# A change to a kernel

A Trainium2 kernel in raw Bass. Each change is traced through the code before it is run; then its result is given, and at the end why.

## The inputs

The reference program's inputs, by name, type and shape:

~~~text
L0_attn_hidden_states: float32 [1, 1024, 256]
L0_attn_q_proj_w: float32 [3072, 256]
L0_attn_kv_a_proj_w: float32 [128, 256]
L0_attn_kv_a_ln_w: float32 [64]
L0_attn_kv_b_proj_w: float32 [4096, 64]
L0_attn_o_proj_w: float32 [256, 2048]
L0_ffn_router_weight: float32 [64, 256]
L0_ffn_gate_up_proj: float32 [64, 256, 192]
L0_ffn_down_proj: float32 [64, 96, 256]
L1_attn_w_f: float32 [256, 256]
L1_attn_w_i: float32 [256, 256]
L1_attn_w_v: float32 [256, 256]
L1_attn_w_q: float32 [256, 256]
L1_attn_w_ro: float32 [256, 256]
L1_attn_w_aux: float32 [256, 256]
L1_attn_w_up: float32 [256, 256]
L1_attn_w_gate: float32 [256, 256]
L1_attn_w_down: float32 [256, 256]
L1_attn_init_state: float32 [256]
L1_ffn_router_w: float32 [256, 8]
L1_ffn_w1: float32 [8, 256, 1024]
L1_ffn_w2: float32 [8, 512, 256]
L1_ffn_w_gate: float32 [256, 1024]
L1_ffn_w_up: float32 [256, 1024]
L1_ffn_w_down: float32 [1024, 256]
~~~

## The kernel

This version passes the check below. Parts that the changes do not touch are left out, as marked.

~~~python
import concourse.bass as bass
from concourse import mybir
from contextlib import ExitStack
P = 128
T, HID = 1024, 256
TILES = T // P
HC = HID // P
HEADS, NOPE, ROPE, VDIM, RANK = 16, 128, 64, 128, 64
QDIM = NOPE + ROPE
PAIRS = HEADS // 2
LN_EPS, RMS_EPS = 1e-5, 1e-6
BANK = 512
MASKED = -1e30
E0, TOP0, CAP, I0 = 64, 8, 128, 96
SLOTS = E0 * CAP
ROW = HID + 2 * TOP0
E1, TOP1, I1, SH = 8, 2, 512, 1024
QUAD = 4
SETS = HEADS // QUAD
GROUPS = TILES * SETS
# ... lines 21 to 23 left out
BLOCKS = T * TOP1 // P + E1 - 1
ROWS_ZEROED = SLOTS // T
EARLY = TOP0 // 2
KEY = T * E0
IN_ADVANCE = 16
IDLE_START = 10
ZEROINGS = ROWS_ZEROED + -(-BLOCKS * P // (T // 2))
def build(nc, x, xT, wq, wq_ropeT, wkv_aT, kv_ln, wkv_b, woT, router0T, gate_up0, down0, w_in, init_state,
# ... lines 32 to 36 left out
    with ctx:
        def sb(name, shape, dt=f32):
            return ctx.enter_context(nc.sbuf_tensor(name, shape, dt))
        def sem(name):
            return ctx.enter_context(nc.semaphore(name))
        def carve(area):
            at = [0]
            def cut(*dims):
# ... lines 45 to 51 left out
                elif len(dims) == 3:
# ... lines 53 to 55 left out
        area1 = sb("area1", [P, HEADS * T])
        area2 = sb("area2", [P, 4 * HC * T])
        area3 = sb("area3", [P, 8192])
        area4 = sb("area4", [P, 6144])
        cutA2, cutA3, cutB4 = carve(area2), carve(area3), carve(area4)
        cutB3, cutC2, cutC3, cutD3, cutD4 = (carve(a) for a in (area3, area2, area3, area3, area4))
        ident = sb("ident", [P, P])
        ident_bf = sb("ident_bf", [P, P], bf16)
# ... lines 64 to 68 left out
        xT_in = cutA2(HC, T)
        sq = cutA2(TILES, RANK)
        keys = cutA2(TILES, P)
        xT_hi = sb("xT_hi", [P, HC, T], f32r)
        xT_lo = sb("xT_lo", [P, HC, T], f32r)
        wkv_a = cutA3(HC, P)
        lnw = sb("lnw", [P, RANK])
        wkb = cutA3(HEADS, RANK)
        wq_h = cutA3(2, HID)
        wv_h = cutA3(2, 2, RANK)
        wo_h = cutA3(2, HID)
        weff = cutA3(2, HC, P)
        weff_hi = sb("weff_hi", [P, 2, HC, P], f32r)
        weff_lo = sb("weff_lo", [P, 2, HC, P], f32r)
        wvo = cutA3(PAIRS * HID)
        ctxS, shares = cutA3(3, HID), cutA3(3, HID)
        qT = area1
        q_hi = sb("q_hi", [P, 2, P], f32r)
        q_lo = sb("q_lo", [P, 2, P], f32r)
        q_his = [q_hi[:]] + [weff_hi[:, u] for u in range(2)]
        q_los = [q_lo[:]] + [weff_lo[:, u] for u in range(2)]
# ... lines 90 to 92 left out
        kT_hi = sb("kT_hi", [P, T], f32r)
        kT_lo = sb("kT_lo", [P, T], f32r)
        neg_max = sb("neg_max", [P, 4])
        pT_hi = [xT_hi[:, 0, 0:BANK], xT_hi[:, 0, BANK:], xT_lo[:, 1, 0:BANK]]
        pT_lo = [xT_lo[:, 0, 0:BANK], xT_lo[:, 0, BANK:], xT_lo[:, 1, BANK:]]
        rsum = sb("rsum", [P, 3, QUAD])
        rinv = sb("rinv", [P, 3, QUAD])
        y = sb("y", [P, HID])
        sgd = sb("sgd", [P, 2, BANK])
        ctxT = sgd[:, 0, :]
        stats = sb("stats", [P, 6])
# ... lines 104 to 111 left out
        zero_rows = area4[:, 6144 - T:]
# ... lines 113 to 146 left out
        first_gu = cutC1(IN_ADVANCE * HC * 2 * I0).rearrange("p (e c n) -> p e c n", e=IN_ADVANCE, c=HC)
        first_dn = cutC1(IN_ADVANCE, HID)[0:I0]
# ... lines 149 to 166 left out
        cutE3 = carve(area3[:, TILES * HID + HC * T:])
        xd = carve(area3[:, TILES * HID:TILES * HID + HC * T])(2, HID)
# ... lines 169 to 172 left out
        iota_b = sb("iota_b", [P, BLOCKS])
# ... lines 174 to 188 left out
        own_cmp = sb("own_cmp", [P, BLOCKS, E1])
        owner = sb("owner", [P, BLOCKS])
        owner_i = sb("owner_i", [P, BLOCKS], i32)
        sl1 = sb("sl1", [P, TILES, TOP1])
        slot1 = sb("slot1", [P, TILES, TOP1], i32)
        weight1 = sb("weight1", [P, TILES, TOP1])
# ... lines 195 to 201 stand in the diff
        pT = [ctx.enter_context(nc.psum_tensor(f"probsT_ps{u}", [P, BANK], f32)) for u in range(2)]
        misc = ctx.enter_context(nc.psum_tensor("misc_ps", [P, BANK], f32))
        acc = ctx.enter_context(nc.psum_tensor("acc_ps", [P, BANK], f32))
        ctx_ps = misc
        def out_of(n):
            return seat_of("out", n)[:, 0:HID]
# ... lines 208 to 216 stand in the diff
            sem(n) for n in ("q_half", "q_split", "scores_ready", "max_ready", "probs_ready"))
        pT_ps, hi_done, lo_done, ctx_step, ctx_copied, rinv_done, out_ready, out_read = (
            sem(n) for n in ("pT_ps", "hi_done", "lo_done", "ctx_step", "ctx_copied", "rinv_done", "out_ready",
                             "out_read"))
        dve_w, dve_ln = sem("dve_w"), sem("dve_ln")
# ... lines 222 to 229 stand in the diff
        sent = [sem(f"sent0_{u}") for u in range(2)]
        last_sends = sem("last_sends")
        consts0, route_step, exp_ready, exp_done, winv_done = (
            sem(n) for n in ("consts0", "route_step", "exp_ready", "exp_done", "winv_done"))
        ld_gu = [sem(f"ld_gu{u}") for u in range(RING // 2)]
        ld_xe = [sem(f"ld_xe{u}") for u in range(RING // 2)]
        moved = [sem(f"moved{u}") for u in range(RING)]
        sent_last = moved[0:TOP0]
        ld_even_row = sem("ld_even_row")
        xeT_ps, xeT_done, gu_ready, silu_done, h_done, ye_ps, ye_done = (
            sem(n) for n in ("xeT_ps", "xeT_done", "gu_ready", "silu_done", "h_done", "ye_ps", "ye_done"))
        (ld_wc, combined, comb_step, x2_done, x2T_psd, x2T_done, fi_ready, vq_ready,
         ug_ready, gates_done, mid_step, z_done, r_done, lu_done, mix_ready, mix_read, x3_done) = (
            sem(n) for n in ("ld_wc", "combined", "comb_step", "x2_done", "x2T_psd",
                             "x2T_done", "fi_ready", "vq_ready", "ug_ready", "gates_done", "mid_step", "z_done",
                             "r_done", "lu_done", "mix_ready", "mix_read", "x3_done"))
        gath = [sem(f"gath{u}") for u in range(2)]
        gath_early = [sem(f"gath_early{u}") for u in range(2)]
        ld_first = sem("ld_first")
        early_summed, sum_step = sem("early_summed"), sem("sum_step")
        (ld_w1, ld_sh, ld_router1, x3T_ps, x3T_done, lg1_ready, d_step, ch1_done, pl1_ready, slots1_ready,
         sent1, tanh1, consts1, gs_ready, gs_silu, hs_done, sh_ready, sh_read, last_go) = (
            sem(n) for n in ("ld_w1", "ld_sh", "ld_router1", "x3T_ps", "x3T_done", "lg1_ready", "d_step",
                             "ch1_done", "pl1_ready", "slots1_ready", "sent1", "tanh1", "consts1", "gs_ready",
                             "gs_silu", "hs_done", "sh_ready", "sh_read", "last_go"))
        ld_w2 = [sem(f"ld_w2_{u}") for u in range(2)]
        ld_xd = [sem(f"ld_xd{u}") for u in range(2)]
        st_yd = [sem(f"st_yd{u}") for u in range(2)]
        (xdT_ps, xdT_half, xdT_done, w1_half, w1_split, w1_used, sgd_done, hd_done, hdT_ps, hdT_done, yd_ps, yd_done,
         final_step, result_done) = (
            sem(n) for n in ("xdT_ps", "xdT_half", "xdT_done", "w1_half", "w1_split", "w1_used", "sgd_done", "hd_done", "hdT_ps", "hdT_done", "yd_ps",
                             "yd_done", "final_step", "result_done"))
        st_out = [sem(f"st_out{u}") for u in range(2)]
        rec_ps = [[half[0], half[1], half[2]], [half[3], pT[0], pT[1]]]
        passed = sem("passed")
        root_done = sem("root_done")
        shw_half, shw_split, x3T_half, x3T_split = (sem(n) for n in ("shw_half", "shw_split", "x3T_half", "x3T_split"))
# ... lines 267 to 282 left out
        def await_weights(eng, e):
            if e < IN_ADVANCE:
                eng.wait_ge(ld_first, 8 * IN_ADVANCE)
            else:
                eng.wait_ge(ld_gu[e % RING // 2], 2 * turn(e - IN_ADVANCE, e % RING))
# ... lines 288 to 297 left out
        def blocks_two(eng, body):
# ... lines 299 to 303 left out
            body(BLOCKS - 1, 0)
        def w1_chunk(eng, i):
            e = eng.value_load(owner_i[0:1, bass.ds(i, 1)], min_val=0, max_val=E1 - 1)
            return [w1_s[:, bass.ds(e * (HC * 2 * I1) + (c * 2 * I1 + part * I1), I1)]
# ... lines 308 to 317 left out
        def tile_of(G):
            return G // SETS
        def blocks_to(G):
            q, g = divmod(G, SETS)
            return SETS * q * (q + 1) // 2 + g * (q + 1)
        def steps_at(G, place):
            if not 0 <= G < GROUPS:
# ... lines 325 to 328 left out
            return [blocks_to(G) + k for k in steps_at(G, place) if k <= tile_of(G)]
        route_places = {(2, 6): "rows", (3, 0): "logits", (3, 4): "place"}
# ... lines 331 to 337 stand in the diff
        for G in range(GROUPS + 1):
            for spot in range(8):
# ... lines 340 to 345 stand in the diff
        tenants += [(what, TILES - 1) for what in route_places.values()]
        def seat(what, n):
            return tenants.index((what, n))
        LENT = pT + [acc, half[3]] + half[0:3]
        long_rows = seat("block", blocks_to(SHORT // QUAD - 2))
        tail = seat("block", blocks_to(GROUPS - 1))
        def seats_in_turn():
            seats, at = [], 0
            for k in range(len(tenants)):
                banks_now = 4 if k < long_rows else 3 if k < tail else 7
                at = at % banks_now
                seats.append(at)
# ... lines 358 to 360 left out
        def seat_of(what, n):
            return LENT[seats[seat(what, n)]]
# ... lines 363 to 394 left out
        def _(sp):
            sp.dma_start(xT_in[:], xT.rearrange("(c p) t -> p c t", p=P)).then_inc(ld_xT, 16)
            sp.dma_start(wkv_a[:], wkv_aT.rearrange("(c p) n -> p c n", p=P)).then_inc(ld_kv, 16)
            sp.dma_start(wkb[:], wkv_b.rearrange("(h a p) r -> a p h r", a=2, p=P)[0]).then_inc(ld_head[0], 16)
            sp.dma_start(lnw[:], bass.AP(kv_ln.tensor, 0, [[0, P], [1, RANK]])).then_inc(ld_head[1], 16)
# ... lines 400 to 403 left out
            def load_head(h, u):
                sp.dma_start(wq_h[:, u, :], wq_v[0:P, h, :]).then_inc(ld_head[u], 16)
                sp.dma_start(weff[:, u, :, RANK:], wr_v[:, :, h, :]).then_inc(ld_head[u], 16)
                sp.dma_start(wv_h[:, u], wv_v[:, h, :].unsqueeze(1).broadcast_to([P, 2, RANK])).then_inc(ld_head[u], 16)
# ... lines 408 to 411 left out
            with sp.Fori(1, PAIRS) as j:
                for u in range(2):
                    sp.wait_ge(wvo_ps, 2 * j - 1 + u)
                    sp.wait_ge(weff_split, 2 * j - 1 + u)
                    for dst, src in ((wq_h[:, u, :], wq_v[0:P, bass.ds(2 * j + u, 1), :]),
                                     (weff[:, u, :, RANK:], wr_v[:, :, bass.ds(2 * j + u, 1), :]),
                                     (wv_h[:, u], wv_v[:, bass.ds(2 * j + u, 1), :].broadcast_to([P, 2, RANK])),
                                     (wo_h[:, u, :], wo_v[:, bass.ds(2 * j + u, 1), :])):
                        sp.dma_start(dst, src).then_inc(ld_head[u], 16)
            sp.dma_start(router0[:], router0T.rearrange("(c p) e -> p c e", p=P)).then_inc(ld_x, 16)
            sp.wait_ge(consts0, 1)
# ... lines 423 to 459 stand in the diff
                    sp.wait_ge(ye_ps, e + 2 - RING)
                sp.dma_start(gu_w[:, u:u + 2], gate_up0[:, bass.ds(e, 2)]).then_inc(ld_gu[u // 2], 16)
                sp.dma_start(dn_w[:, u:u + 2, :], down0[:, bass.ds(e, 2), :]).then_inc(ld_gu[u // 2], 16)
            def load_rows(e, u):
                if past(e, RING):
                    sp.wait_ge(xeT_ps, e + 2 - RING)
                    sp.wait_ge(home_done, e + 2 - RING)
# ... lines 467 to 474 stand in the diff
            sp.dma_start(router1_s[:], router1.rearrange("(c p) e -> p c e", p=P)).then_inc(ld_router1, 16)
            def load_w1(e):
                sp.dma_start(w1_s[:, e * HC * 2 * I1:(e + 1) * HC * 2 * I1].rearrange("p (c f) -> p c f", c=HC),
                             w1[e].rearrange("(c p) f -> p c f", p=P)).then_inc(ld_w1, 16)
            sp.wait_ge(pT_ps, blocks_to(GROUPS))
# ... lines 480 to 486 left out
            for e in range(RING, IN_ADVANCE + RING, 2):
                load_rows(e, e % RING)
                if e < 2 * RING:
                    load_weights(IN_ADVANCE + e - RING, e % RING)
            with sp.Fori(1 + IN_ADVANCE // RING, E0 // RING) as i:
# ... lines 492 to 494 left out
            homes_v = ye_d[SLOTS:, :].rearrange("(t p k) n -> t p (k n)", p=P, k=TOP0)
# ... lines 496 to 528 left out
            def load_block(i, u):
                if past(i, 2):
                    sp.wait_ge(xdT_ps, i - 1)
                sp.dma_start(xd[:, u, :], xd_v[:, bass.ds(i, 1), :]).then_inc(ld_xd[u], 16)
# ... lines 533 to 535 left out
            def load_w2(i, u):
# ... lines 537 to 540 left out
                sp.dma_start(w2_b[:, u:u + 1], w2[:, bass.ds(e, 1)]).then_inc(ld_w2[u], 16)
            def load_step(i, u):
                if before(i, BLOCKS - 1):
# ... lines 544 to 550 left out
            with sp.Fori(1, BLOCKS // 2) as i:
                for u in range(2):
                    load_step(2 * i + u, u)
            load_step(BLOCKS - 1, 0)
# ... lines 555 to 560 left out
        def _(pool):
            pool.memset(ident[:], 0.0).then_inc(made, 1)
            pool.memset(causal[:], 0.0).then_inc(made, 1)
            pool.memset(minus_half[:], -0.5).then_inc(made, 1)
            pool.wait_ge(made, 3)
            pool.affine_select(out=ident[:], in_=ident[:], compare_op=ALU.not_equal, fill=1.0, base=0,
                               pattern=[[-1, P]], channel_multiplier=1).then_inc(made, 1)
# ... lines 568 to 579 stand in the diff
                      allow_small_or_imprecise_dtypes=True).then_inc(consts0, 1)
            pool.wait_ge(consts0, 3)
            pool.tensor_scalar(by_expert, iota_e[:], 1.0 - KEY, float(E0 * KEY), ALU.mult, ALU.add).then_inc(consts0, 1)
            pool.iota(iota_b[:], pattern=[[1, BLOCKS]], base=0, channel_multiplier=0,
                      allow_small_or_imprecise_dtypes=True).then_inc(consts1, 1)
            pool.iota(iota_r[:], pattern=[[P, TILES]], base=0, channel_multiplier=0,
                      allow_small_or_imprecise_dtypes=True).then_inc(consts1, 1)
# ... lines 587 to 595 stand in the diff
            pool.tensor_tensor(rms[:], ms[:], minus_half[:], ALU.pow).then_inc(dve_step, 1)
            def split_q(m):
                qt, h = divmod(2 * m, HEADS)
                two = qT[:, h * T:(h + 2) * T].rearrange("p (h t) -> p h t", h=2)[:, :, qt * P:(qt + 1) * P]
# ... lines 600 to 603 left out
                pool.tensor_tensor(q_los[m % 3], two, q_his[m % 3].bitcast(f32), ALU.subtract).then_inc(q_split, 1)
            def rstd_of(k, s=0):
                pool.wait_ge(var_done, k + 1)
# ... lines 607 to 613 stand in the diff
                pool.wait_ge(exp_done, t + 1)
                pool.indirect_dma_start(xe_d, bass.IndirectOffsetOnAxis(send_i[:, t, k:k + 1], 0), x1_rows[:, t, :],
# ... lines 616 to 621 left out
            def pool_slot(G, i, n):
                if n % 2 == 0 and n // 2 + 3 < TILES * PAIRS:
                    split_q(n // 2 + 3)
                if i == 1:
                    for g in outs_at(G):
# ... lines 627 to 633 stand in the diff
                if SETS + 2 <= G < GROUPS and (G % SETS, i) == (2, 0):
                    rstd_of(tile_of(G) - 1)
# ... lines 636 to 640 left out
            def send_home(e, u):
                hold(pool, ye_done, e + 1)
                hold(pool, home_done, e + 2 - u % 2)
                pool.indirect_dma_start(ye_d, bass.IndirectOffsetOnAxis(home_i[:, u:u + 1], 0),
                                        ye[:, u, :], None).then_inc(moved[u], 16)
            pool.wait_ge(zeroed, 16 * ZEROINGS)
# ... lines 647 to 677 left out
            pool.wait_ge(st_yd[0], 16 * (BLOCKS - BLOCKS // 2))
            pool.wait_ge(st_yd[1], 16 * (BLOCKS // 2))
            for t in range(TILES):
                for k in range(TOP1):
                    pool.indirect_dma_start(last_rows[:, t, k, :], None, yd_d,
                                            bass.IndirectOffsetOnAxis(slot1[:, t, k:k + 1], 0)).then_inc(moved[t], 16)
# ... lines 684 to 686 left out
        def _(act):
# ... lines 688 to 690 left out
            def weff_copy(h, u):
                act.wait_ge(weff_ps, h + 1)
                act.copy(weff[:, u, :, 0:RANK],
                         pT[u][:, 0:HC * RANK].rearrange("p (c r) -> p c r", c=HC)).then_inc(weff_f32, 1)
            def q_copy(h, u):
                hold(act, qT_ps, h + 1)
                act.activation(qT[:, bass.ds(h * T, T)], banks[u][:], ACT.Copy,
# ... lines 698 to 701 left out
            with act.Fori(1, PAIRS) as j:
# ... lines 703 to 707 left out
            def exp_probs(n):
# ... lines 709 to 712 left out
                if row_before(n) >= 0:
                    act.wait_ge(pT_ps, blocks_to(row_before(n) // QUAD + 1))
                if n >= 3 * QUAD:
                    act.wait_ge(rinv_done, n // QUAD - 2)
                s, k = stat_of(n)
                act.activation(row_of(n)[:, 0:L], score_bank(n)[:, 0:L], ACT.Exp, bias=neg_max[:, n % 4:n % 4 + 1],
                               accum_out=rsum[:, s, k:k + 1]).then_inc(probs_ready, 1)
            def copy_hi(b):
                act.wait_ge(pT_ps, b + 1)
                if b >= 3:
                    act.wait_ge(ctx_step, b - 2)
                act.activation(pT_hi[b % 3], seat_of("block", b)[:], ACT.Copy).then_inc(hi_done, 1)
# ... lines 725 to 730 stand in the diff
                    act.wait_ge(logits_done, t)
                act.copy(x1T[:], seat_of("rows", t)[:, 0:HID].rearrange("p (c n) -> p c n", c=HC)).then_inc(x1T_done, 1)
            def exp_choices(t):
                act.wait_ge(exp_ready, t + 1)
                act.activation(exps[:, t, :], top_v[:, t, 1:], ACT.Exp, accum_out=wsum[:, t:t + 1]).then_inc(exp_done, 1)
            for n in range(AHEAD):
                exp_probs(n)
            def act_slot(G, i, n):
                for place in (2 * i, 2 * i + 1):
                    if route_at(G, place) == "rows":
# ... lines 741 to 746 stand in the diff
                    exp_probs(m)
                if SETS + 2 <= G < GROUPS and (G % SETS, i) == (3, 3):
# ... lines 749 to 756 left out
            def expert_out(e, u):
# ... lines 758 to 760 left out
                act.wait_ge(home_done, e + 2 - u % 2)
# ... lines 762 to 767 left out
            def copy_x2T(t, u):
                act.wait_ge(x2T_psd, t + 1)
                act.copy(x2T[:, u], x1T_ps_c).then_inc(x2T_done, 1)
                hold(act, x2_done, t + 1)
                act.activation(x1_flat[:, bass.ds(t * ROW, HID)], x2[:, u, :], ACT.Copy).then_inc(x2T_done, 1)
# ... lines 773 to 796 left out
            def round_weights(n):
# ... lines 798 to 800 left out
                for m, w in enumerate((sh_g, sh_u)):
                    act.copy(shw_hi[:, n % 2, m], w[:, :, k * P:(k + 1) * P]).then_inc(shw_half, 1)
# ... lines 803 to 808 left out
            for c in range(HC):
                act.wait_ge(x3T_ps, c + 1)
                act.copy(x3T[:, c, 0:BANK], half[2 * c]).then_inc(x3T_done, 1)
# ... lines 812 to 814 left out
            act.copy(x3T[:, 0, BANK:], half[1]).then_inc(x3T_done, 1)
# ... lines 816 to 834 left out
            def block_T(i, u):
# ... lines 836 to 838 left out
                act.copy(xdT_hi[:, u], x1T_ps_c).then_inc(xdT_half, 1)
            def round_w1(i, chunks, js):
                for j in js:
                    if past(i, 1):
                        act.wait_ge(w1_used, CHUNKS * (i - 1) + j + 1)
                    act.copy(w1_hi[j], chunks[j]).then_inc(w1_half, 1)
            def block_out(i, u):
# ... lines 846 to 848 left out
                act.copy(yd[:, u, :], acc[:, 0:HID]).then_inc(yd_done, 1)
                act.wait_ge(yd_done, i + 1)
                act.dma_start(yd_v[:, bass.ds(i, 1), :], yd[:, u, :]).then_inc(st_yd[u], 16)
# ... lines 852 to 863 left out
            def block_steps(i, u):
                ahead = before(i, BLOCKS - 2)
# ... lines 866 to 870 left out
                if before(i, BLOCKS - 1):
# ... lines 872 to 874 left out
                if not before(i, BLOCKS - 2):
                    if before(i, BLOCKS - 1):
                        act.wait_ge(w1_used, CHUNKS * BLOCKS)
                    round_weights(SC + i - (BLOCKS - 2))
# ... lines 879 to 881 left out
            with act.Fori(1, BLOCKS // 2 - 1) as i:
                for u in range(2):
                    block_steps(2 * i + u, u)
            for i in range(BLOCKS - 3, BLOCKS):
# ... lines 886 to 892 stand in the diff
        @block.vector
        def _(dve):
            dve.wait_ge(ld_xT, 16)
# ... lines 896 to 907 left out
            def wvo_copy(m):
                hold(dve, wvo_ps, 2 * m + 2)
                for b in range(2):
                    ins = dve.tensor_copy(wvo[b * RANK:(b + 1) * RANK, bass.ds(m * HID, HID)],
                                          misc[b * RANK:(b + 1) * RANK, b * HID:(b + 1) * HID])
# ... lines 913 to 917 left out
            dve.tensor_scalar(ms[:], ms[:], 1.0 / RANK, RMS_EPS, ALU.mult, ALU.add).then_inc(dve_step, 1)
            split_weff(0, 0, 0)
            split_weff(1, 1, 0)
            dve.tensor_copy(keys[:, :, RANK:], kv_ps[:, :, RANK:]).then_inc(keys_done, 1)
            dve.wait_ge(dve_step, 3)
            dve.wait_ge(ld_head[1], 16 + 64)
            for t in range(TILES):
                dve.scalar_tensor_tensor(keys[:, t, 0:RANK], kv_ps[:, t, 0:RANK], rms[:, t:t + 1], lnw[:],
# ... lines 926 to 938 left out
            with dve.Fori(2, PAIRS) as j:
# ... lines 940 to 946 left out
            def copy_lo(b):
                dve.wait_ge(pT_ps, b + 1)
                dve.wait_ge(hi_done, b + 1)
                dve.tensor_tensor(pT_lo[b % 3], seat_of("block", b)[:], pT_hi[b % 3].bitcast(f32),
                                  ALU.subtract).then_inc(lo_done, 1)
# ... lines 952 to 958 stand in the diff
                if g >= 3:
                    dve.wait_ge(out_ready, g - 2)
                for b, other in ((0, 1), (1, 0)):
                    mine_, its = (slice(k * RANK, (k + 1) * RANK) for k in (b, other))
# ... lines 963 to 966 left out
            def add_out(g):
                t, first = g // SETS, g % SETS == 0
# ... lines 969 to 987 left out
            def attention_variance(t):
                dve.wait_ge(out_read, (t + 1) * SETS)
# ... lines 990 to 992 left out
            def read_logits(t):
                dve.wait_ge(logits_done, t + 1)
                dve.tensor_copy(logits, seat_of("logits", t)[:, 0:E0]).then_inc(logits_read, 1)
# ... lines 996 to 1020 left out
            def assign(t):
# ... lines 1022 to 1024 left out
                dve.tensor_tensor(place, seat_of("place", t)[:, 0:E0], by_expert, ALU.add).then_inc(place_read, 1)
# ... lines 1026 to 1042 left out
            dve.tensor_copy(latent[:, :, 0:RANK], keys[:, :, 0:RANK]).then_inc(keys_done, 1)
# ... lines 1044 to 1098 left out
            dve.reciprocal(wsum[:], wsum[:]).then_inc(winv_done, 1)
# ... lines 1100 to 1109 left out
            def find_mine(e, u):
# ... lines 1111 to 1113 left out
                if past(e, 2):
                    dve.wait_ge(home_done, e)
                shape = [P, 2, TOP0]
                for a, test in enumerate((ALU.is_equal, ALU.is_lt)):
                    dve.tensor_tensor(mine[:, a], xe[:, u:u + 2, HID:HID + TOP0],
                                      iota_e[:, bass.ds(e, 2)].unsqueeze(2).broadcast_to(shape), test).then_inc(home_step, 2)
                dve.wait_ge(home_step, 5 * e + 2)
                dve.tensor_tensor(mine[:, 0, :, 1:], mine[:, 0, :, 1:], xe[:, u:u + 2, HID + TOP0 + 1:],
                                  ALU.mult).then_inc(home_step, 2)
            def find_home(e, u):
                dve.wait_ge(home_step, 5 * e + 6)
# ... lines 1125 to 1127 left out
                dve.tensor_reduce(hw[:, :, u:u + 2], mine, AX.X, ALU.add).then_inc(home_step, 2)
                dve.wait_ge(home_step, 5 * e + 8)
                dve.tensor_tensor(hw[:, 1, u:u + 2], hw[:, 1, u:u + 2], xe[:, u:u + 2, HID + TOP0],
# ... lines 1131 to 1137 stand in the diff
            find_home(0, 0)
            gated(0, 0)
            for e in range(E0):
# ... lines 1141 to 1146 left out
                elif e % 2 and e + 1 < E0:
                    find_home(e + 1, (e + 1) % RING)
            def combine(t, u):
# ... lines 1150 to 1161 left out
                dve.scalar_tensor_tensor(y_odd, y_even, wsum[:, bass.ds(t, 1)], x1_flat[:, bass.ds(t * ROW, HID)],
# ... lines 1163 to 1165 left out
            def combine_first():
                dve.wait_ge(ld_first, 8 * IN_ADVANCE + 16)
# ... lines 1168 to 1202 left out
            def add_mix(t, u):
# ... lines 1204 to 1207 left out
                dve.tensor_tensor(y[:], acc[:, 0:HID], x1_flat[:, bass.ds(t * ROW, HID)], ALU.add).then_inc(mix_read, 1)
# ... lines 1209 to 1250 left out
            dve.tensor_copy(x3T[:, 1, BANK:], half[3]).then_inc(x3T_done, 1)
            split_x3(0)
# ... lines 1253 to 1259 stand in the diff
            link(ins)
            for t in range(TILES):
# ... lines 1262 to 1266 left out
            for k in range(TOP1):
                link(dve.tensor_tensor(oh1[:, :, k, :], iota_e[:, 0:E1].unsqueeze(1).broadcast_to(sh4),
                                       tf1[:, :, k:k + 1].broadcast_to(sh4), ALU.is_equal))
# ... lines 1270 to 1280 left out
            link(dve.tensor_tensor(blk_cmp[:], pl1[:, TILES, :].unsqueeze(2).broadcast_to(sh5),
                                   iota_r[:].unsqueeze(1).broadcast_to(sh5), ALU.is_gt))
# ... lines 1283 to 1381 left out
            def last_norm(t):
                if t >= TILES // 2:
                    dve.wait_ge(root_done, t + 1 - TILES // 2)
                    dve.reciprocal(rstd[:, t:t + 1], root[:, t:t + 1]).then_inc(rstd_done, 1)
# ... lines 1386 to 1393 left out
            dve.wait_ge(yd_ps, BLOCKS)
            for c in range(SC):
                if c == SC - 1:
                    for u in range(2):
                        dve.wait_ge(st_yd[u], 16 * (BLOCKS // 2 + (1 - u) * (BLOCKS % 2)))
# ... lines 1399 to 1407 left out
            for t in range(TILES // 2, TILES):
# ... lines 1409 to 1412 left out
                elif t == TILES // 2 + 1:
# ... lines 1414 to 1419 left out
        def _(pe):
# ... lines 1421 to 1423 left out
                pe.matmul(out_ap, lh, rl, start=False, stop=False)
                return pe.matmul(out_ap, ll, rh, start=False, stop=stop)
# ... lines 1426 to 1432 stand in the diff
            for t in range(TILES):
                for c in range(HC):
# ... lines 1435 to 1437 left out
            def absorb(h, u, i):
# ... lines 1439 to 1441 left out
                for c in range(HC):
                    last = pe.matmul(pT[u][:, c * RANK:(c + 1) * RANK], wq_h[:, u, c * P:(c + 1) * P],
                                     wkb[:, bass.ds(h, 1), :], start=True, stop=True)
# ... lines 1445 to 1482 left out
            pe.wait_ge(wvo_done, PAIRS)
            def scores(n):
                bank = score_bank(n)
                pe.wait_ge(q_split, n // 2 + 1)
                if heads_before(n) > 0:
                    pe.wait_ge(probs_ready, heads_before(n))
                if n == SHORT + 1:
                    await_read(*max((tenants[j] for j in range(long_rows) if seats[j] == 3), key=tenants.index))
                q = q_his[n // 2 % 3][:, n % 2, :], q_los[n // 2 % 3][:, n % 2, :]
                L = (n // HEADS + 1) * P
                for b in range(0, L, BANK):
# ... lines 1494 to 1496 left out
                    if diag:
                        last = pe.matmul(bank[:, L - P:L], ident_bf[:], causal[:], start=False, stop=True)
                last.then_inc(scores_ready, 1)
            def take_seat(what, n):
                at = seat_before(what, n)
                if at is None:
                    return
                await_read(*tenants[at])
            def await_read(before_it, k):
                if before_it == "out":
                    pe.wait_ge(out_read, k + 1)
                elif before_it == "block":
                    pe.wait_ge(hi_done, k + 1)
                    pe.wait_ge(lo_done, k + 1)
                elif before_it == "rows":
# ... lines 1512 to 1517 stand in the diff
                b = blocks_to(G) + k
                pe.wait_ge(probs_ready, QUAD * (G + 1))
                take_seat("block", b)
                for i in range(QUAD):
                    last = pe.transpose(seat_of("block", b)[:, i * P:(i + 1) * P],
                                        row_of(QUAD * G + i)[:, k * P:(k + 1) * P], ident[:])
                last.then_inc(pT_ps, 1)
            def context(G, k):
# ... lines 1526 to 1531 left out
                        pe.wait_ge(keys_done, TILES + 3)
# ... lines 1533 to 1538 stand in the diff
                m = g % SETS * 2
                for a in range(2):
# ... lines 1541 to 1543 left out
            def transpose_x1(t):
                pe.wait_ge(x1_done, t + 1)
                take_seat("rows", t)
                for c in range(HC):
                    last = pe.transpose(seat_of("rows", t)[:, c * P:(c + 1) * P], x1[:, t, c * P:(c + 1) * P], ident[:])
                last.then_inc(x1T_psd, 1)
            def route(t):
                pe.wait_ge(ld_x, 32)
                pe.wait_ge(x1T_done, t + 1)
                take_seat("logits", t)
                for c in range(HC):
                    last = pe.matmul(seat_of("logits", t)[:, 0:E0], x1T[:, c, :], router0[:, c, :], start=c == 0, stop=c == HC - 1)
                last.then_inc(logits_done, 1)
            def count_places(t):
                pe.wait_ge(chosen_done, t + 1)
                take_seat("place", t)
                place_ps = seat_of("place", t)[:, 0:E0]
# ... lines 1561 to 1566 left out
            def steps(G, place):
# ... lines 1568 to 1570 left out
                elif what == "logits":
                    route(tile_of(G) - 1)
                elif what == "place":
# ... lines 1574 to 1579 left out
            def pe_slot(G, i, n):
                steps(G, 2 * i)
# ... lines 1582 to 1587 stand in the diff
            head_slots(pe_slot)
            run_idle(8)
# ... lines 1590 to 1600 left out
            def transpose_rows(e, u):
# ... lines 1602 to 1607 left out
                for c in range(HC):
                    last = pe.transpose(pT[u % 2][:, c * P:(c + 1) * P], xe[:, u, c * P:(c + 1) * P], ident[:])
# ... lines 1610 to 1802 left out
            pe.wait_ge(hd_done, BLOCKS)
# ... lines 1804 to 1847 left out
~~~

## The check

Each version is built for the chip and then run in the instruction-level simulator with its race detector on. The run must end, and the outputs must be finite and agree with the reference within bounds. A version can fail by a data race, a semaphore race, a deadlock, NaN or inf, wrong values, a read of memory that it has not written, or a refusal by the build. The simulator fills memory that was never written with NaN and refuses most reads of bytes that still belong to an earlier tile.

## Change 1, to the kernel above

~~~diff
--- before.py
+++ after.py
@@ -195,7 +195,6 @@
         result = area1[:, TILES * TOP1 * HID:TILES * (TOP1 + 1) * HID].rearrange("p (t n) -> p t n", t=TILES)
         xd_d = nc.dram_tensor("xd_d", (BLOCKS * P, HID), f32).ap()
         yd_d = nc.dram_tensor("yd_d", (BLOCKS * P, HID), f32).ap()
-        shares_d = nc.dram_tensor("shares_d", (GROUPS, QUAD // 2, 2, P), f32).ap()
         xe_d = nc.dram_tensor("xe_d", (KEY, ROW), f32).ap()
         ye_d = nc.dram_tensor("ye_d", (SLOTS + T * TOP0, HID), f32).ap()
         banks = [ctx.enter_context(nc.psum_tensor(f"scores{u}", [P, 2 * BANK], f32)) for u in range(2)]
@@ -208,9 +207,10 @@
         half = [banks[u][:, b * BANK:(b + 1) * BANK] for u in range(2) for b in range(2)]
         ld_x, ld_xT, ld_kv = (sem(n) for n in ("ld_x", "ld_xT", "ld_kv"))
         ld_head = [sem(f"ld_head{u}") for u in range(2)]
-        consts, made = sem("consts"), sem("made")
+        made = sem("made")
         x_split, kv_ready, keys_done, kT_ps, k_split, ctx_summed, ctx_shared = (
             sem(n) for n in ("x_split", "kv_ready", "keys_done", "kT_ps", "k_split", "ctx_summed", "ctx_shared"))
+        shares_ps, shares_done = sem("shares_ps"), sem("shares_done")
         weff_ps, weff_f32, weff_split, wvo_ps, wvo_done, qT_ps, qT_done = (
             sem(n) for n in ("weff_ps", "weff_f32", "weff_split", "wvo_ps", "wvo_done", "qT_ps", "qT_done"))
         q_half, q_split, scores_ready, max_ready, probs_ready = (
@@ -222,8 +222,7 @@
         dve_step, var_done, rstd_done, x1_done = (
             sem(n) for n in ("dve_step", "var_done", "rstd_done", "x1_done"))
         block = ctx.enter_context(nc.Block())
-        rows_zeroed, homes_made, home_step, home_done = (
-            sem(n) for n in ("rows_zeroed", "homes_made", "home_step", "home_done"))
+        rows_zeroed, home_step, home_done = (sem(n) for n in ("rows_zeroed", "home_step", "home_done"))
         zeroed, x1T_psd, x1T_done, logits_done, logits_read, chosen_done, place_done, place_read, send_done = (
             sem(n) for n in ("zeroed", "x1T_psd", "x1T_done", "logits_done", "logits_read", "chosen_done",
                              "place_done", "place_read", "send_done"))
@@ -331,7 +330,7 @@
         def route_at(G, place):
             return route_places.get((G % SETS, place)) if SETS + 2 <= G < GROUPS else None
         def out_slot(g):
-            return g + (2 if g >= 2 else 3)
+            return g + 2
         def outs_at(G):
             return [g for g in range(GROUPS) if out_slot(g) == G]
         tenants = []
@@ -340,6 +339,8 @@
                 if route_at(G, spot):
                     tenants.append((route_at(G, spot), tile_of(G) - 1))
                 tenants += [("block", b) for b in blocks_at(G - 1, spot)]
+                if spot == 3 and 0 <= G - 1 < GROUPS:
+                    tenants.append(("shares", G - 1))
                 if spot == 5:
                     tenants += [("out", g) for g in outs_at(G)]
         tenants += [("out", g) for g in outs_at(GROUPS + 1)]
@@ -423,37 +424,13 @@
             for b in range(SLOTS // T):
                 sp.dma_start(xe_d[b * T:(b + 1) * T, :].rearrange("(p b a) n -> p b (a n)", p=P, b=4),
                              zero_rows[:, 0:2 * ROW].unsqueeze(1).broadcast_to([P, 4, 2 * ROW])).then_inc(rows_zeroed, 16)
-            def zero(j):
-                b = j + SLOTS // T
-                if b < 2 * SLOTS // T:
-                    sp.dma_start(ye_d[b * T:(b + 1) * T, :].rearrange("(p b a) n -> p b (a n)", p=P, b=2),
-                                 zero_rows[:].unsqueeze(1).broadcast_to([P, 2, T])).then_inc(zeroed, 16)
-                    return
-                b = (j - SLOTS // T) * T // 2
+            for b in range(SLOTS // T, 2 * SLOTS // T):
+                sp.dma_start(ye_d[b * T:(b + 1) * T, :].rearrange("(p b a) n -> p b (a n)", p=P, b=2),
+                             zero_rows[:].unsqueeze(1).broadcast_to([P, 2, T])).then_inc(zeroed, 16)
+            for b in range(0, BLOCKS * P, T // 2):
                 n = min(T // 2, BLOCKS * P - b)
                 sp.dma_start(xd_d[b:b + n, :].rearrange("(p a) n -> p (a n)", p=P),
                              zero_rows[:, 0:n * HID // P]).then_inc(zeroed, 16)
-            def spread_shares(g):
-                sp.wait_ge(rinv_done, g + 1)
-                sp.dma_start(shares_d[g].rearrange("a b p -> p (a b)"), rinv[:, g % 3, :],
-                             allow_slow_non_contiguous=True).then_inc(ld_kv, 16)
-                if g >= 3:
-                    sp.wait_ge(ctx_shared, g - 2)
-                sp.wait_ge(ld_kv, 16 * (g + 2))
-                for b in range(2):
-                    sp.dma_start(shares[b * RANK:(b + 1) * RANK, g % 3, :].rearrange("p (a n) -> p a n", a=2),
-                                 bass.AP(shares_d.tensor, (g * QUAD + b) * P, [[0, RANK], [2 * P, 2], [1, P]])).then_inc(ld_xT, 16)
-            def load_first(e):
-                sp.dma_start(first_gu[:, e:e + 4], gate_up0[:, e:e + 4]).then_inc(ld_first, 16)
-                sp.dma_start(first_dn[:, e:e + 4, :], down0[:, e:e + 4, :]).then_inc(ld_first, 16)
-            for g in range(GROUPS):
-                spread_shares(g)
-                if 0 <= g - 2 * SETS < ZEROINGS:
-                    zero(g - 2 * SETS)
-                if g == GROUPS - 2:
-                    sp.wait_ge(q_split, TILES * PAIRS)
-                    load_first(0)
-                    load_first(4)
             xe_v = xe_d[0:SLOTS, :].rearrange("(p e) n -> p e n", p=P)
             def load_weights(e, u):
                 if past(e, IN_ADVANCE + RING):
@@ -467,8 +444,10 @@
                 sp.dma_start(xe[:, u:u + 2, :], xe_v[:, bass.ds(e, 2), :]).then_inc(ld_xe[u // 2], 16)
             sp.wait_ge(rows_zeroed, 16 * ROWS_ZEROED)
             sp.wait_ge(zeroed, 16 * ZEROINGS)
-            for e in range(8, IN_ADVANCE, 4):
-                load_first(e)
+            sp.wait_ge(q_split, TILES * PAIRS)
+            for e in range(0, IN_ADVANCE, 4):
+                sp.dma_start(first_gu[:, e:e + 4], gate_up0[:, e:e + 4]).then_inc(ld_first, 16)
+                sp.dma_start(first_dn[:, e:e + 4, :], down0[:, e:e + 4, :]).then_inc(ld_first, 16)
             sp.dma_start(w_c, w_in).then_inc(ld_wc, 16)
             sp.dma_start(wo_c, w_mix).then_inc(ld_wc, 16)
             sp.dma_start(init2[:], init_state).then_inc(ld_router1, 16)
@@ -568,12 +547,12 @@
             pool.affine_select(out=causal[:], in_=causal[:], compare_op=ALU.is_ge, fill=MASKED, base=0,
                                pattern=[[-1, P]], channel_multiplier=1).then_inc(made, 1)
             pool.wait_ge(made, 5)
-            pool.tensor_copy(ident_bf[:], ident[:]).then_inc(consts, 1)
+            pool.tensor_copy(ident_bf[:], ident[:]).then_inc(made, 1)
             pool.memset(zero_rows[:], 0.0).then_inc(consts0, 1)
             pool.memset(ones_bf[:], float(E0)).then_inc(made, 1)
             pool.memset(earlier[:], float(E0)).then_inc(made, 1)
             pool.memset(chosen_before[:, 0, :], 0.0).then_inc(made, 1)
-            pool.wait_ge(made, 8)
+            pool.wait_ge(made, 9)
             pool.affine_select(out=earlier[:], in_=earlier[:], compare_op=ALU.is_gt, fill=0.0, base=0,
                                pattern=[[1, P]], channel_multiplier=-1).then_inc(consts0, 1)
             pool.iota(iota_e[:], pattern=[[1, E0]], base=0, channel_multiplier=0,
@@ -587,9 +566,9 @@
             pool.memset(ones_e[:], 1.0).then_inc(consts1, 1)
             pool.memset(last_eps[:], LN_EPS).then_inc(consts1, 1)
             pool.iota(first_home, pattern=[[P * TOP0, TILES]], base=SLOTS, channel_multiplier=TOP0,
-                      allow_small_or_imprecise_dtypes=True).then_inc(homes_made, 1)
+                      allow_small_or_imprecise_dtypes=True).then_inc(consts1, 1)
             pool.iota(no_home, pattern=[[1, E0]], base=0, channel_multiplier=E0,
-                      allow_small_or_imprecise_dtypes=True).then_inc(homes_made, 1)
+                      allow_small_or_imprecise_dtypes=True).then_inc(consts1, 1)
             pool.memset(cb1[:, 0, :], 0.0).then_inc(consts1, 1)
             pool.memset(tally[:], 0.0).then_inc(consts1, 1)
             pool.wait_ge(dve_step, 2)
@@ -607,7 +586,7 @@
                 pool.tensor_tensor(rstd[:, s:s + 1], mv[:, s, 1:2], minus_half[:, 0:1], ALU.pow).then_inc(rstd_done, 1)
             def share(g):
                 pool.wait_ge(ctx_summed, 2 * g + 2)
-                pool.wait_ge(ld_xT, 16 + 32 * (g + 1))
+                pool.wait_ge(shares_done, g + 1)
                 pool.tensor_tensor(ctxS[:, g % 3, :], ctxS[:, g % 3, :], shares[:, g % 3, :], ALU.mult).then_inc(ctx_shared, 1)
             def send(t, k):
                 pool.wait_ge(send_done, t + 1)
@@ -627,7 +606,7 @@
                         share(g)
                 t, at = divmod(n - 2 * HEADS, HEADS)
                 if t == 0 and at == 0:
-                    pool.wait_ge(homes_made, 2)
+                    pool.wait_ge(consts1, 6)
                     pool.wait_ge(rows_zeroed, 16 * ROWS_ZEROED)
                 if 0 <= t < TILES - 1 and (t < TILES - 2 and at % 2 or t == TILES - 2 and at < TOP0):
                     send(t, at // 2 if t < TILES - 2 else at)
@@ -725,6 +704,11 @@
             def copy_ctx(G):
                 act.wait_ge(ctx_step, blocks_to(G + 1))
                 act.copy(ctxT, ctx_ps[:]).then_inc(ctx_copied, 1)
+            def copy_shares(g):
+                act.wait_ge(shares_ps, g + 1)
+                if g >= 3:
+                    act.wait_ge(ctx_shared, g - 2)
+                act.copy(shares[:, g % 3, :], seat_of("shares", g)[:, 0:HID]).then_inc(shares_done, 1)
             def copy_x1T(t):
                 act.wait_ge(x1T_psd, t + 1)
                 if t:
@@ -741,6 +725,8 @@
                         copy_x1T(tile_of(G) - 1)
                     for b in blocks_at(G - 1, place):
                         copy_hi(b)
+                if i == 2 and 0 <= G - 1 < GROUPS:
+                    copy_shares(G - 1)
                 if i == QUAD - 1 and 0 <= G - 1 < GROUPS:
                     copy_ctx(G - 1)
                 for m in heads_at(n):
@@ -886,7 +872,7 @@
                 block_steps(i, i % 2)
             act.wait_ge(hd_done, BLOCKS)
             shared_act(1)
-            act.wait_ge(consts1, 6)
+            act.wait_ge(consts1, 8)
             for t in range(TILES // 2, TILES):
                 act.wait_ge(dve_ln, 2 * (3 * TILES + t) + 2)
                 act.activation(root[:, t:t + 1], mv[:, t, 1:2], ACT.Sqrt, bias=last_eps[:]).then_inc(root_done, 1)
@@ -952,7 +938,7 @@
             def invert(G):
                 dve.wait_ge(probs_ready, QUAD * (G + 1))
                 if G >= 3:
-                    dve.wait_ge(ld_kv, 16 * (G - 1))
+                    dve.wait_ge(shares_ps, G - 2)
                 dve.reciprocal(rinv[:, G % 3, :], rsum[:, G % 3, :]).then_inc(rinv_done, 1)
             def sum_context(g):
                 dve.wait_ge(ctx_copied, g + 1)
@@ -1131,7 +1117,7 @@
                                   ALU.add).then_inc(home_step, 2)
                 dve.wait_ge(home_step, 5 * e + 10)
                 dve.tensor_tensor(home_i[:, u:u + 2], hw[:, 1, u:u + 2], no_home[:, bass.ds(e, 2)], ALU.max).then_inc(home_done, 2)
-            dve.wait_ge(homes_made, 2)
+            dve.wait_ge(consts1, 6)
             copy_xeT(0, 0)
             copy_xeT(1, 1)
             find_mine(0, 0)
@@ -1253,7 +1239,7 @@
             split_weights(1)
             link = chain(dve, d_step)
             dve.wait_ge(lg1_ready, 1)
-            dve.wait_ge(consts1, 6)
+            dve.wait_ge(consts1, 8)
             link(dve.tensor_copy(lg1[:], misc[:, 0:TILES * E1].rearrange("p (t e) -> p t e", t=TILES)))
             for t in range(TILES):
                 ins = dve.max(tv1[:, t, :], lg1[:, t, :])
@@ -1426,7 +1412,7 @@
             def run_idle(n, bank=misc):
                 for _ in range(n):
                     pe.matmul(bank[:, 0:P], ident[:], ident[:], start=True, stop=True)
-            pe.wait_ge(consts, 1)
+            pe.wait_ge(made, 6)
             run_idle(IDLE_START)
             pe.wait_ge(ld_xT, 16)
             pe.wait_ge(ld_kv, 16)
@@ -1512,6 +1498,8 @@
                     pe.wait_ge(x1T_done, k + 1)
                 elif before_it == "logits":
                     pe.wait_ge(logits_read, k + 1)
+                elif before_it == "shares":
+                    pe.wait_ge(shares_done, k + 1)
                 else:
                     pe.wait_ge(place_read, k + 1)
             def transpose_probs(G, k):
@@ -1533,6 +1521,13 @@
                 pe.matmul(ctx_ps[:], latent[:, k, :], pT_hi[b % 3], start=k == 0, stop=False)
                 pe.wait_ge(lo_done, b + 1)
                 pe.matmul(ctx_ps[:], latent[:, k, :], pT_lo[b % 3], start=False, stop=k == tile_of(G)).then_inc(ctx_step, 1)
+            def spread_shares(g):
+                pe.wait_ge(rinv_done, g + 1)
+                take_seat("shares", g)
+                for a in range(2):
+                    mixed = rinv[:, g % 3, 2 * a:2 * a + 2].unsqueeze(2).broadcast_to([P, 2, RANK])
+                    last = pe.transpose(seat_of("shares", g)[:, a * P:(a + 1) * P], mixed, ident[:])
+                last.then_inc(shares_ps, 1)
             def output(g):
                 pe.wait_ge(ctx_shared, g + 1)
                 take_seat("out", g)
@@ -1582,6 +1577,8 @@
                 for m in heads_at(n):
                     scores(m)
                 steps(G, 2 * i + 1)
+                if i == 1 and 0 <= G - 1 < GROUPS:
+                    spread_shares(G - 1)
                 if i == 2:
                     for g in outs_at(G):
                         output(g)
~~~

### Trace

1. Hunks, in order.
- `shares_d` is deleted from DRAM.
- `consts` is deleted; `shares_ps` and `shares_done` are added.
- `homes_made` is deleted.
- `out_slot(g)` becomes g+2 for all g (groups 0 and 1 were g+3).
- `tenants` gains ("shares", G-1) after the blocks of spot 3.
- SP: the zeroings are issued at once, the DMA spread of shares is gone, and all `first_gu`/`first_dn` loads follow `q_split` 64.
- Pool: the `ident_bf` copy increments `made` (wait 8 becomes 9), and the two home iotas increment `consts1`. `share` waits on `shares_done`.
- ACT: new `copy_shares`, called at i == 2; `consts1` 6 becomes 8.
- DVE: `invert` waits `shares_ps`; the `consts1` waits become 6 and 8.
- PE: waits `made` 6; new `spread_shares` at i == 1; `await_read` gains a "shares" branch.

2. `made`: three memsets give 3, two affine_selects give 5, and the `ident_bf` copy gives 6. `ones_bf`, `earlier` and `chosen_before` give 9. PE waits 6. Could a later memset supply the sixth count? Every increment is on Pool, whose queue is strict FIFO. The Q7 cores may overlap, but an instruction completes only when all eight have finished, and each core takes its work in order. The sixth count therefore belongs to the copy, and `wait_ge(made, 9)` covers all nine.

3. `consts1`: iota_b 1, iota_r 2, ones_e 3, last_eps 4, first_home 5, no_home 6, cb1 7, tally 8. The waits of 6 cover both home tables. The waits of 8 in ACT and DVE cover cb1, tally and last_eps. The counts agree.

4. Zeroings: `range(8, 16)` is 8 DMAs. BLOCKS = 16+7 = 23, so 2944 rows in steps of 512 are 6 DMAs. The total is 14, and ZEROINGS = 8+6 = 14. The old `zero(j)` covered the same rows, and `wait_ge(consts0, 1)` still precedes the reads of `zero_rows`.

5. Removed SP waits: rinv_done up to 32, ctx_shared up to 29, and the ld_kv waits. What did they guard besides shares? The first-expert weights go to the C1 carve, and `wait_ge(q_split, TILES * PAIRS)` (64) still precedes them, so every qT read has completed. The places of `w_c`, `wo_c` and `init2` are in lines left out. No printed line shows a clash.

6. Values of the spread. `mixed` is rinv[:, 2a:2a+2] repeated 64 times. The transpose gives out[j, p] = rinv[p, 2a + j//64]. The old DMA put rinv[p, 2a+b] at partitions 64b.., columns 128a+p. The two are equal. The output is 256 fp32 columns, 1 KiB of a 2 KiB bank. fp32 in and fp32 out is legal for a transpose, and the stride-0 step is along the free dimension, with partitions from dim 0.

7. Buffer reuse. `rinv` slot g%3 is rewritten by `invert(G)` after `shares_ps` G-2, which is spread G-3: right. `shares` slot g%3 is rewritten after `ctx_shared` g-2, which is share g-3: right. `share(g)` waits `shares_done` g+1, and the copy of group g is in slot g+1, with the share in slot g+2. Moving out 0 and out 1 to slots 2 and 3 fits this too.

8. Is PE order the tenant order? In slot G, PE runs steps 0 to 3, then `spread_shares(G - 1)`, then steps 4 and 5, then `output`. The list puts shares after the blocks of spot 3 and "out" after those of spot 5. They agree.

9. Can PE need the shares seat before ACT empties it? ACT at i == 2 first runs `for place in (2 * i, 2 * i + 1)`, that is places 4 and 5, with `copy_hi(b)` for each block. Only then does it run `copy_shares(G - 1)`. Each `copy_hi` waits `pT_ps` b+1. So every block of places 4 and 5 must be transposed before `shares_done` rises. A seat cycle that closes on one of those blocks would be fatal.

10. Count seats in an early slot with four banks, if places 4 and 5 hold one block each: shares at s, block 4 at s+1, block 5 at s+2, out at s+3. Nothing returns to s before the copy. With "place" added on the same condition, out would reach s; it waits `shares_done`, and ACT does not need out first, so it closes.

11. Middle slots have three banks (`3 if k < tail`). Without a route step: shares s, block 4 s+1, block 5 s+2, out s. Out waits `shares_done`, and ACT already has both blocks. This closes if places 4 and 5 hold one block each.

12. Slots with G % 4 == 3 have `(3, 4): "place"`, listed before the block of spot 4. Take G = 31: it is below GROUPS = 32, and group 30 is of tile 7 with eight blocks. `tail` starts only with the first block of group 31, in slot 32, so three banks hold here. With one block per place: shares s, place s+1, block of spot 4 s+2, block of spot 5 s+3 = s. `take_seat("block", b)` for the latter then runs `pe.wait_ge(shares_done, k + 1)` with k = 30. PE stands there before incrementing `pT_ps`. ACT stands in `copy_hi` of that very block, in front of `copy_shares(30)`. No other engine increments `shares_done`. Neither can move.

13. Does this rest on left-out lines? The body of `steps_at` and the end of `seats_in_turn` are not printed. The cycle as counted in step 12 needs a block in each of places 4 and 5 and seats taken in turn. `at % banks_now` and the name point to turns, and eight blocks spread over the places of one slot make both places occupied likely. The same pattern may arise in slots 19, 23 or 27. A distribution finishing the transposes earlier would avoid it.

14. Does a different engine order break the cycle? ACT and PE run their streams in program order, and LDWEIGHTS pull-ahead cannot pass a semaphore wait that holds the matmuls' input to an occupied bank. The old version had no tenant read by ACT after later blocks: rows are copied before the blocks of their place, while logits and place are read by DVE.

15. Weighing. Counters, zeroings and share values close. The remaining fault is the circular wait between PE's `take_seat` on a spot-5 block and ACT's late `copy_shares` in three-bank slots with a "place" tenant. It would hold on every schedule, subject to the unprinted spread of blocks. The forecast is a deadlock.

Verdict before the run: it deadlocks (chance of passing: 36 in 100).

### Result

The version was refused by the build.

~~~text
AssertionError: matmul: the stationary operand (lhsT) lowers to [[12, 128], [1, 2], [0, 64]], which must be a [K, M] pattern with exactly one free dimension (got 3 dims including the partition dim); slice or rearrange lhsT so its free dims merge (the compiler back end: "RHS AP can only have one free dimension")
  line 1585, in _: head_slots(pe_slot)
  line 394, in head_slots: body(G, i, QUAD * G + i)
  line 1581, in pe_slot: spread_shares(G - 1)
  line 1529, in spread_shares: last = pe.transpose(seat_of("shares", g)[:, a * P:(a + 1) * P], mixed, ident[:])
~~~

## Trying a fix

The message refuses the stationary operand of the transpose in `spread_shares`. `mixed` takes two columns of `rinv` and repeats each `RANK` times, so it lowers to partitions [12, 128] and free dimensions [1, 2] and [0, 64]. Steps 1 and 0 cannot merge, while one free dimension is allowed. The added `mixed` line set this off; step 6 checked only its values. A repair must feed one column at a time, [0, 64], into 64 output partitions at 64b and columns at 128a: four transposes, with no new buffer. No other printed transpose has such an operand. Behind the refusal, steps 9 to 12 give a likely circular wait: the "shares" tenant precedes spot 4, but ACT empties it after place 5. Moving `copy_shares` before the copies of places 4 and 5 restores tenant order.

~~~diff
--- before.py
+++ after.py
@@ -721,4 +721,6 @@
                 exp_probs(n)
             def act_slot(G, i, n):
+                if i == 2 and 0 <= G - 1 < GROUPS:
+                    copy_shares(G - 1)
                 for place in (2 * i, 2 * i + 1):
                     if route_at(G, place) == "rows":
@@ -726,6 +728,4 @@
                     for b in blocks_at(G - 1, place):
                         copy_hi(b)
-                if i == 2 and 0 <= G - 1 < GROUPS:
-                    copy_shares(G - 1)
                 if i == QUAD - 1 and 0 <= G - 1 < GROUPS:
                     copy_ctx(G - 1)
@@ -1526,6 +1526,8 @@
                 take_seat("shares", g)
                 for a in range(2):
-                    mixed = rinv[:, g % 3, 2 * a:2 * a + 2].unsqueeze(2).broadcast_to([P, 2, RANK])
-                    last = pe.transpose(seat_of("shares", g)[:, a * P:(a + 1) * P], mixed, ident[:])
+                    for b in range(2):
+                        h = 2 * a + b
+                        one = rinv[:, g % 3, h:h + 1].broadcast_to([P, RANK])
+                        last = pe.transpose(seat_of("shares", g)[b * RANK:(b + 1) * RANK, a * P:(a + 1) * P], one, ident[:])
                 last.then_inc(shares_ps, 1)
             def output(g):
~~~

Each stationary operand now has the single free dimension [0, 64], and the four outputs tile the 128 partitions and 256 columns with the same values. One increment on the last transpose keeps the count. PE issues the spread before places 4 and 5, so the earlier ACT wait closes no new cycle there. The remaining risks are a refusal of step 0 or of the output at partition 64, and a DVE reader order in left-out lines that the added tenant upsets. Chance of passing: 72 in 100.

The patched version was refused by the build.

~~~text
DOES NOT COMPILE: (Matmult: I-7602)Source Kernel "kernel:"File "kernel.py",line 1531 [INTERNAL_ERROR] [NCC_IBIR151] PSUM partition on transpose matrix multiplication outputs must be 0, got partition 64 instead!
[cut]
~~~

### A second try, on top of the first

The free-dimension refusal is gone, so the first cause was right, but its patch fell short: it brought in this new refusal itself. The PSUM output of this float32 transpose must start at partition 0, and b = 1 in `spread_shares` starts at 1 * 64 = 64. The repair has to keep one column per stationary operand and start at partition 0. Each of the four columns can be repeated `P` times, [0, 128], and transposed over all partitions into columns 128h: 4 * 128 = 512, exactly `BANK`. `copy_shares` then takes, for half b, the blocks h = 2a + b. `wvo_copy` takes halves of `misc` in the same way. Two copies raise `shares_done` twice per group, so its two waits become 2 * (g + 1) and 2 * (k + 1).

~~~diff
--- before.py
+++ after.py
@@ -587,5 +587,5 @@
             def share(g):
                 pool.wait_ge(ctx_summed, 2 * g + 2)
-                pool.wait_ge(shares_done, g + 1)
+                pool.wait_ge(shares_done, 2 * (g + 1))
                 pool.tensor_tensor(ctxS[:, g % 3, :], ctxS[:, g % 3, :], shares[:, g % 3, :], ALU.mult).then_inc(ctx_shared, 1)
             def send(t, k):
@@ -709,5 +709,7 @@
                 if g >= 3:
                     act.wait_ge(ctx_shared, g - 2)
-                act.copy(shares[:, g % 3, :], seat_of("shares", g)[:, 0:HID]).then_inc(shares_done, 1)
+                for b in range(2):
+                    act.copy(shares[b * RANK:(b + 1) * RANK, g % 3, :].rearrange("p (a n) -> p a n", a=2),
+                             seat_of("shares", g)[b * RANK:(b + 1) * RANK, :].rearrange("p (a s n) -> p a s n", a=2, s=2)[:, :, b, :]).then_inc(shares_done, 1)
             def copy_x1T(t):
                 act.wait_ge(x1T_psd, t + 1)
@@ -1500,5 +1502,5 @@
                     pe.wait_ge(logits_read, k + 1)
                 elif before_it == "shares":
-                    pe.wait_ge(shares_done, k + 1)
+                    pe.wait_ge(shares_done, 2 * (k + 1))
                 else:
                     pe.wait_ge(place_read, k + 1)
@@ -1525,9 +1527,7 @@
                 pe.wait_ge(rinv_done, g + 1)
                 take_seat("shares", g)
-                for a in range(2):
-                    for b in range(2):
-                        h = 2 * a + b
-                        one = rinv[:, g % 3, h:h + 1].broadcast_to([P, RANK])
-                        last = pe.transpose(seat_of("shares", g)[b * RANK:(b + 1) * RANK, a * P:(a + 1) * P], one, ident[:])
+                for h in range(QUAD):
+                    one = rinv[:, g % 3, h:h + 1].broadcast_to([P, P])
+                    last = pe.transpose(seat_of("shares", g)[:, h * P:(h + 1) * P], one, ident[:])
                 last.then_inc(shares_ps, 1)
             def output(g):
~~~

Every transpose now starts at partition 0 with one free dimension. On partitions of half b the copies read columns 256a + 128b and write 128a, the wanted values. The doubled counts cover both copies before `share` reads and before the bank is reused. No access passes the 512 columns of a seat. What remains is the risk from left-out DVE orders, since the added tenant shifts seats, and any fault that the two refusals hid. Chance of passing: 74 in 100.

The patched version passed the check.

The run confirms that the build accepts these operands and outputs and that the check's values hold, though not on a chip. The patch cures the fault. It gives up the two-transpose spread and single copy for four and two, and each group's spread now fills all 512 columns of its seat, where 256 were used before. The first try's "A repair must feed one column at a time" and the second's "has to keep one column per stationary operand" are false: repeats of both columns written out in SBUF would do. "step 6 checked only its values" is false too: it checked size, dtype and partitions. Moving `copy_shares` rests on left-out lines; no run tested it alone.

## Why change 1 failed

The deciding rule comes from the first message: the stationary operand must be a `[K, M]` pattern whose free dimensions merge into one. A merge would need the outer step to equal the inner step times the inner count, and a repeat at step 0 inside a step-1 slice does not meet that. Before the change a DMA through `shares_d` spread the shares, so no matmul operand was involved. The second message adds a rule for the output: a float32 transpose, as here, writes PSUM from partition 0.

The trace in hindsight. Step 6 went wrong. It examined this operand and said "the stride-0 step is along the free dimension, with partitions from dim 0". It took that for sufficient and never wrote out the pattern for the stationary side. The Trainium skill's SBUF page on partitions coming from dim 0 supports the partition half only. The value arithmetic of step 6 stands.

The deadlock of steps 9 to 15 is neither shown nor refuted, since neither refused version reached the simulator. It is likely rather than shown, as step 13 admits about the block spread. The patched version runs `copy_shares(G - 1)` before the loop over places 4 and 5, so ACT frees the seat before it waits for those blocks, and no run had the mended operand with the old order. Even if real, that cycle would not have been the first failure seen: step 15 should have put the build's refusal first.

To carry over. When a change feeds a sliced and broadcast view to a matmul or transpose as its stationary operand, write out its [step, count] pairs and check that the free dimensions merge into one. A repeat at step 0 inside a step-1 slice of several elements does not merge. For a float32 transpose, check also that the PSUM output starts at partition 0.
